# A change to a kernel

A Trainium2 kernel in raw Bass. Each change is traced through the code before it is run; then its result is given, and at the end why.

## The inputs

The reference program's inputs, by name, type and shape:

~~~text
x: float32 [64, 55, 55, 96]
L0_conv_raw_kernel: float32 [96, 25, 25]
L0_conv_bias: float32 [96]
L1_attn_w1: float32 [192, 96]
L1_attn_bn1_gamma: float32 [192]
L1_attn_bn1_beta: float32 [192]
L1_attn_bn1_mean: float32 [192]
L1_attn_bn1_var: float32 [192]
L1_attn_r: float32 [192, 192]
L1_attn_i: float32 [192, 192]
L1_attn_rb: float32 [192]
L1_attn_ib: float32 [192]
L1_attn_w2: float32 [96, 192]
L1_attn_bn2_gamma: float32 [96]
L1_attn_bn2_beta: float32 [96]
L1_attn_bn2_mean: float32 [96]
L1_attn_bn2_var: float32 [96]
L1_ffn_W1: float32 [384, 96]
L1_ffn_b1: float32 [384]
L1_ffn_W2: float32 [96, 384]
L1_ffn_b2: float32 [96]
~~~

## The kernel

This version passes the check below. Parts that the changes do not touch are left out, as marked.

~~~python
from contextlib import ExitStack
import numpy as np
import concourse.bass as bass
from concourse import mybir
ALU = mybir.AluOpType
ACT = mybir.ActivationFunctionType
F32 = mybir.dt.float32
F16 = mybir.dt.float16
F8 = mybir.dt.float8e5
B = 64
R = 55
C = 96
H = 192
HH = H // 2
# ... lines 15 to 18 left out
DIL = 3
BN_EPS = 1e-5
LN_EPS = 1e-5
GR = 6
GC = 19
GP = GR * GC
# ... lines 25 to 32 left out
DEEP = 4
ITEMS = 2 * B
BLK = 3
KINDS = ((0, 18, ((1, 0, 18), (0, 0, 10), (2, 8, 18))),
         (HALO, 10, ((1, 4, 14), (0, 4, 10), (2, 8, 14))))
def conv_items(x):
    cols = [len(range(xr, R, DIL)) for xr in range(DIL)]
    v = np.zeros((2, BLK * GR, GC, C, DIL, 2, B), np.float32)
    for xr in range(DIL):
        for n in range(2):
            v[0, :, :cols[xr], :, xr, n] = x[:, n + 1::DIL, xr::DIL].transpose(1, 2, 3, 0)
            rows = x[:, 0::DIL, xr::DIL].transpose(1, 2, 3, 0)
# ... lines 45 to 49 left out
def conv_bands(raw):
    out = np.zeros((128, C, TROWS, GC), np.float32)
# ... lines 52 to 58 left out
    return np.ascontiguousarray(out.reshape(128, E, EC * TW).transpose(1, 0, 2))
U = 121
S = 25
N = U * S
# ... lines 63 to 74 stand in the diff
KC = 8
TOK = JC * U
AR = 3
# ... lines 78 to 81 left out
GATE = 10
JOIN = 12
MIX = 14
INV = 15
# ... lines 86 to 89 left out
UP = 41
DOWN = 42
FIRST = -9
# ... lines 93 to 100 stand in the diff
def here(n):
    return 0 <= n < CHUNKS
def upto(n):
    return max(0, min(n, CHUNKS))
def transform_constants():
    k1 = 2 * np.arange(SLOTS)[None, :] + np.arange(2)[:, None]
    real = (k1 < KH).astype(float)
    ang = 2 * np.pi * np.arange(U)[:, None, None] * k1[None] / U
    fa = np.stack([np.cos(ang), -np.sin(ang)], axis=1) * real
    fa = fa.reshape(U, M)
    w = np.where(k1 == 0, 0.5, 1.0) * real
    k = k1[:, :, None] + U * np.arange(S)
    th = 2 * np.pi * ((np.arange(S)[:, None, None, None] * k[None]) % N) / N
    co, si = np.cos(th) / R, np.sin(th) / R
    fb = np.zeros((S, 2, 2, PAIRS_K, 2, 2, S))
    ib = np.zeros((2, 2, S, PAIRS_K, S, 2, 2))
    for kk in range(2):
        for p in range(PAIRS_K):
            if not real[kk, p]:
                continue
            c, d = co[:, kk, p], si[:, kk, p]
            fb[:, 0, kk, p, 0, kk], fb[:, 1, kk, p, 0, kk] = c, d
            fb[:, 0, kk, p, 1, kk], fb[:, 1, kk, p, 1, kk] = -d, c
# ... lines 124 to 131 stand in the diff
        def sb(name, shape, dt=F32):
            return ctx.enter_context(nc.sbuf_tensor(name, shape, dt))
        def sem(name):
            return ctx.enter_context(nc.semaphore(name))
        toep = [sb(f"toep{s}", [128, EC, TW]) for s in range(2)]
        xin = [sb(f"xin{s}", [128, CG, DIL, BLK, ITEMS]) for s in range(RING)]
        xo = [[sb(f"xo{k}{s}", [128, KINDS[k][1], R, EC]) for s in range(2)] for k in range(2)]
        cbias = sb("conv_cbias", [128, C])
        unit = sb("unit", [GP, GP])
        ps = [ctx.enter_context(nc.psum_tensor(f"cps{s}", [128, 512], F32)) for s in range(2 * DEEP)]
# ... lines 142 to 151 left out
        PER = EC * DIL
        STEP = CG * DIL
        GK = GP // 16 * 16
        LOADS = 16 * (1 + GP - GK)
# ... lines 156 to 169 left out
        def _(sp):
            def load_taps(e):
                if e >= 2:
                    sp.wait_ge(lat_done, 2 * PER * (e - 1))
                sp.dma_start(toep[e % 2][:, :, :],
                             bands[e].rearrange("p (c t) -> p c t", c=EC)).then_inc(toep_in[e % 2], 16)
            def store(t, n):
                e, k = t // 2, t % 2
                r0, r1 = parts(k)[n]
                if on_dve(t, n):
                    sp.wait_ge(biased[1], 1)
                else:
                    sp.wait_ge(biased[0], biases_before(t, n))
# ... lines 183 to 188 left out
            for t in range(PASSES):
                e, k = t // 2, t % 2
                for g in range(NG):
                    n = t * NG + g
                    if n >= RING:
                        sp.wait_ge(lat_done, STEP * (n - RING + 1))
                    v = xin[n % RING][:, :, :, :, :].rearrange("p c x q i -> p (c x q i)")
                    sp.dma_start(v[0:GK, :], xh[k, e * NG + g, 0:GK]).then_inc(x_in[n % RING], 16)
# ... lines 197 to 208 left out
            for k in range(2):
                for s in range(2):
                    sp.wait_ge(stored[k][s], 32 * len(parts(k)) * E // 2)
        @block.scalar
        def _(act):
            act.dma_start(cbias[:, :], cb.rearrange("(a c) -> a c", a=1).broadcast_to([128, C])).then_inc(cb_in, 16)
            act.dma_start(unit[:, :], identity[0:GP, 0:GP]).then_inc(unit_in, 16)
            for t in range(PASSES):
                e, k = t // 2, t % 2
                o0, rows, _ = KINDS[k]
                if e >= 2:
                    act.wait_ge(stored[k][e % 2], 32 * len(parts(k)) * (e // 2))
                for n in range(PER):
                    m, xr = t * PER + n, n % DIL
# ... lines 223 to 225 left out
                    nc.scalar.activation(xo[k][e % 2][:, :, xr::DIL, n // DIL],
                                         turned_x.rearrange("p (r x) -> p r x", r=rows)[:, :, 0:cols],
                                         ACT.Copy).then_inc(copied, 1)
# ... lines 229 to 235 left out
        def _(pool):
# ... lines 237 to 243 left out
        def _(dve):
            for t in range(PASSES):
                e, k = t // 2, t % 2
                rows = KINDS[k][1]
                for n in range(PER):
                    m, xr = t * PER + n, n % DIL
# ... lines 250 to 253 left out
                    nc.vector.scalar_tensor_tensor(v, lat, 1.0, v, ALU.add, ALU.mult).then_inc(gated, 1)
# ... lines 255 to 258 left out
        def _(pe):
            pe.wait_ge(unit_in, 16)
            for t in range(PASSES):
                e, k = t // 2, t % 2
                o0, _, blocks = KINDS[k]
                if k == 0:
                    pe.wait_ge(toep_in[e % 2], 16 * (e // 2 + 1))
                for n in range(PER):
                    m, c, xr = t * PER + n, n // DIL, n % DIL
                    g = t * NG + c // CG
                    if n % STEP == 0:
                        pe.wait_ge(x_in[g % RING], LOADS * (g // RING + 1))
                    if m >= DEEP:
                        pe.wait_ge(gated, m - DEEP + 1)
                    for i, (q, r0, r1) in enumerate(blocks):
                        at = r0 - GR * q + GR
                        xb = xin[g % RING][0:GP, c % CG, xr, q, :]
                        last = nc.tensor.matmul(ps[2 * (m % DEEP)][:, (r0 - o0) * GC:(r1 - o0) * GC], xb,
                                                toep[e % 2][0:GP, c, at * GC:(at + r1 - r0) * GC],
                                                start=(i == 0), stop=(i == BLK - 1))
                        last = nc.tensor.transpose(ps[2 * (m % DEEP) + 1][:, q * GP:(q + 1) * GP], xb, unit[:, :])
                    last.then_inc(lat_done, 1)
def mixer_stage(nc, x1, p, a_d, g_d, out):
    with ExitStack() as ctx:
        def sb(name, shape, dt=F32):
            return ctx.enter_context(nc.sbuf_tensor(name, shape, dt))
# ... lines 285 to 301 stand in the diff
        b2q = sb("b2q", [U, C], F16)
        tok = [sb(f"tok{s}", [U, E, S, EC]) for s in range(2)]
        toks = [sb(f"toks{s}", [U, JC, C + 1]) for s in range(2)]
# ... lines 305 to 316 stand in the diff
        t8 = t_res[:, :, :].rearrange("p s c -> p (s c)").rearrange("p (e s c) -> p e s c", e=E, s=S)
        ident8 = sb("ident8", [U, U], F8)
# ... lines 319 to 324 left out
        bn = sb("bn", [U, 2 * S, 6])
        mean2 = [sb(f"mean{s}", [U, 2 * S]) for s in range(2)]
        rstd = [sb(f"rstd{s}", [U, 2 * S]) for s in range(2)]
        diff = sb("diff", [U, 2 * S])
        var = sb("var", [U, 2 * S])
        sq = sb("sq", [U, 2 * S])
        ps = ctx.enter_context(nc.psum_tensor("ps", [128, 8, 512], F32))
        with ExitStack() as wctx:
# ... lines 333 to 339 stand in the diff
            gam1 = stage[0:HH, 292:294]
            var1 = stage[0:HH, 294:296]
            gam2 = stage[0:C, 296:297]
            var2 = stage[0:C, 297:298]
# ... lines 344 to 355 stand in the diff
            w_step = wsem("w_step")
            w_scaled = wsem("w_scaled")
# ... lines 358 to 364 stand in the diff
                def ld(dst, src):
# ... lines 366 to 376 stand in the diff
                ld(b2n, p["b2"].rearrange("(a c) -> a c", a=1).broadcast_to([U, C]))
                ld(gam1, p["g1"].rearrange("(a p) -> p a", a=2))
                ld(var1, p["v1"].rearrange("(a p) -> p a", a=2))
                ld(gam2, p["g2"].rearrange("(p a) -> p a", a=1))
                ld(var2, p["v2"].rearrange("(p a) -> p a", a=1))
                for n, k in enumerate(("g1", "be1", "me1", "v1")):
# ... lines 383 to 396 stand in the diff
                steps = [0]
                def then(ins):
                    steps[0] += 1
                    ins.then_inc(w_step, 1)
                    dve.wait_ge(w_step, steps[0])
                nc.vector.memset(stage[:, 320 + FM * C:352 + FM * C], 0.0).then_inc(w_clear, 1)
                dve.wait_ge(w_in, 16 * (LOADS - 1))
                last = None
                for v, n in zip((var1, var2, rows[3], rows2[3]), newton):
                    nc.vector.tensor_scalar(n[0], v, BN_EPS, None, ALU.add)
                nc.vector.tensor_scalar(nrd[:, :], rd[:, :], -1.0, None, ALU.mult).then_inc(w_var, 1)
# ... lines 408 to 426 left out
                then(nc.vector.tensor_tensor(rows2[0], rows2[0], rows2[3], ALU.mult))
                for a in range(2):
                    nc.vector.tensor_scalar(w1n[:, a, :], w1n[:, a, :], gam1[:, a:a + 1], None, ALU.mult)
                then(nc.vector.tensor_scalar(w2n, w2n, gam2, None, ALU.mult))
                then(nc.vector.tensor_reduce(gam1, w1n, mybir.AxisListType.X, ALU.add))
                then(nc.vector.tensor_scalar(gam1, gam1, 1.0 / C, None, ALU.mult))
# ... lines 433 to 436 left out
                nc.vector.tensor_tensor(rows[2], rows[2], rows[0], ALU.mult)
                then(nc.vector.tensor_tensor(rows2[2], rows2[2], rows2[0], ALU.mult))
# ... lines 439 to 466 stand in the diff
                for n in newton:
                    last = nc.scalar.activation(n[1], n[0], ACT.Sqrt)
                last.then_inc(w_root, 1)
            @block.tensor
            def _(pe):
                pe.wait_ge(w_in, 16 * (LOADS - 1))
                pe.wait_ge(w_scaled, 1)
# ... lines 474 to 480 stand in the diff
                                               ident[0:C, 0:C])
                for m in range(FM):
                    for r in range(2):
                        for h in range(2):
                            last = nc.tensor.matmul(ps[64 * h:64 * h + 64, 4 + r, 64 * m:64 * m + 64],
# ... lines 486 to 498 left out
        acol_in = [sem(f"acol_in{q}") for q in range(4)]
        x_done = sem("x_done")
        c_ready = sem("c_ready")
        m_ready = sem("m_ready")
        v_ready = sem("v_ready")
        v_cut = sem("v_cut")
        s_ready = sem("s_ready")
        d_ready = sem("d_ready")
        w2_done = sem("w2_done")
        w2_ready = sem("w2_ready")
        i_done = sem("i_done")
        g_ready = sem("g_ready")
        g_stored = [sem(f"g_stored{q}") for q in range(4)]
# ... lines 512 to 529 left out
        ln_step = sem("ln_step")
        tok_stats = sem("tok_stats")
# ... lines 532 to 542 stand in the diff
            return 0 if k < B else S, 2 * S if 0 <= k - 5 < B else S
        def uses(n, s, r):
# ... lines 545 to 549 left out
        def _(sp):
            def store_rows(n):
                i, (c0, c1) = n // NS, tokens(n)
                for h in range(2):
                    sp.wait_ge(a_ready[h], n + 1)
                sp.dma_start(a_d[i, c0:c1, :, :].rearrange("s m h -> m s h"),
                             arow[n % AR][:, 0:c1 - c0, :]).then_inc(a_stored[n % AR], 16)
            def load_columns(i, q):
                for s in range(AR):
# ... lines 559 to 577 stand in the diff
                    sp.dma_start(grow[m0:m0 + M // 2, c0:c1, :],
                                 g_d[i, c0:c1].rearrange("s m c -> m s c")[m0:m0 + M // 2]).then_inc(grow_in[h], 16)
                if i:
                    sp.wait_ge(t2_ready, (i - 1) * NS + 4 * h + 4)
                sp.dma_start(t8[:, :, c0:c1, :].rearrange("p e s c -> p e (s c)"),
                             x1s[i, :, :, c0:c1, :].rearrange("u e s c -> u e (s c)")).then_inc(res_in[h], 16)
            def load_tokens(k):
                if k >= 2:
                    sp.wait_ge(tok_scaled, (k - 1) * NS)
                sp.dma_start(tok[k % 2][:, :, :, :].rearrange("p e s c -> p e (s c)"),
                             x1s[k].rearrange("u e s c -> u e (s c)")).then_inc(tok_in[k % 2], 16)
            def store_out(n):
                i, (c0, c1) = n // NS, tokens(n)
                sp.wait_ge(o_ready, n + 1)
                sp.dma_start(outs[i, :, c0:c1, :], o_sb[n % OR][:, 0:c1 - c0, :]).then_inc(o_stored[n % OR], 16)
            for g in SLOTS_G:
# ... lines 594 to 608 left out
                if here(g - DOWN - 1):
                    store_out(g - DOWN - 1)
            for s in range(OR):
                sp.wait_ge(o_stored[s], 16 * uses(CHUNKS - 1, s, OR))
        @block.gpsimd
        def _(pool):
            b2 = b2q[:, :].unsqueeze(1).broadcast_to([U, JC, C])
            def cut_value(t):
                pool.wait_ge(v_ready, t + 1)
# ... lines 618 to 625 stand in the diff
                c0, c1 = tokens(n)
                z = z16[n % 2][:, 0:c1 - c0, :]
# ... lines 628 to 634 left out
            def scale(n):
# ... lines 636 to 641 left out
                nc.gpsimd.tensor_tensor(v, tok[k % 2][:, :, c0:c1, :].rearrange("p e j c -> p j e c"), r,
                                        ALU.mult).then_inc(tok_scaled, 1)
            for g in SLOTS_G:
# ... lines 645 to 649 left out
                if here(g - SCALE):
                    scale(g - SCALE)
                if here(g - DOWN):
                    finish(g - DOWN)
        @block.scalar
        def _(act):
            def out_turn2(n):
# ... lines 657 to 659 left out
                    act.wait_ge(f1_done, n - XR + 1)
                nc.scalar.activation(xq[n % XR][:, 0:w * U].rearrange("p (j t) -> p j t", t=U),
# ... lines 662 to 677 stand in the diff
                if t >= 2:
                    act.wait_ge(s_ready, t - 1)
                nc.scalar.activation(gc[t % 2][:, 0:n, :], xr, ACT.Identity, bias=rb[:, hf:hf + 1],
                                     scale=rd[:, hf:hf + 1])
                nc.scalar.activation(xr, xr, ACT.Abs, bias=rb[:, hf:hf + 1],
                                     scale=rd[:, hf:hf + 1]).then_inc(c_ready, 1)
            def relu(n, part):
                s0, s1 = halves(n)[part]
                act.wait_ge(w1_done, 2 * n + part + 1)
                if n:
# ... lines 688 to 705 stand in the diff
                if n >= 2:
                    act.wait_ge(o_ready, n - 1)
                nc.scalar.activation(z16[n % 2][:, 0:w, :].rearrange("p j c -> p (j c)"),
                                     ps[0:U, DOWNP, 0:w * C], ACT.Copy).then_inc(z_ready, 1)
            def out_turn(n):
# ... lines 711 to 714 left out
                nc.scalar.activation(xnt[n % 2][:, 0:w, :],
                                     ps[0:C + 1, TURNED, :].rearrange("p (j t) -> p j t", j=JC)[:, 0:w, 0:U],
                                     ACT.Copy).then_inc(xnt_ready, 1)
            def out_up(n):
# ... lines 719 to 722 left out
                nc.scalar.activation(y16[n % 2][:, :, 0:w], ps[:, MIXP:MIXP + FM, 0:w],
                                     ACT.Copy).then_inc(y16_ready, 1)
# ... lines 725 to 728 left out
            def rows_out(n, part):
                s0, s1 = halves(n)[part]
                c0 = tokens(n)[0]
                act.wait_ge(a_done, 2 * n + part + 1)
                if part == 0 and n >= AR:
                    act.wait_ge(a_stored[n % AR], 16 * (n // AR))
                nc.scalar.activation(arow[n % AR][:, s0 - c0:s1 - c0, :].rearrange("p j h -> p (j h)"),
                                     ps[0:M, ROW, 0:(s1 - s0) * H], ACT.Copy).then_inc(a_ready[part], 1)
# ... lines 737 to 758 stand in the diff
                    out_turn(g - TURN)
                if here(g):
                    relu(g, 1)
                if here(g - UP):
                    out_up(g - UP)
        @block.vector
        def _(dve):
            def then(ins, k, n):
                ins.then_inc(ln_step, 1)
                dve.wait_ge(ln_step, k * LN_STEPS + n)
# ... lines 769 to 792 left out
            def widen_bias(n):
# ... lines 794 to 801 left out
                if n >= 2:
                    dve.wait_ge(f2_done, n - 1)
# ... lines 804 to 818 stand in the diff
                nc.vector.scalar_tensor_tensor(dv, xi, rd[:, hf:hf + 1], gq[t % 2][:, 0:n, :], ALU.mult, ALU.add)
                if t >= 2:
                    dve.wait_ge(d_ready, t - 1)
# ... lines 822 to 831 stand in the diff
                if n >= 2:
                    dve.wait_ge(turned2, n - 1)
                for j in range(c0, c1):
                    last = nc.vector.tensor_scalar(xn2[n % 2][:, j - c0, :], t2[i % 2][:, j, :],
                                                   mean2[k][:, S + j:S + j + 1], rstd[k][:, S + j:S + j + 1],
                                                   ALU.subtract, ALU.mult, saturate=False)
# ... lines 838 to 849 left out
            def residual(n):
# ... lines 851 to 855 left out
                nc.vector.tensor_tensor(t2[i % 2][:, c0:c1, :].rearrange("p j (e c) -> p j e c", e=E),
                                        ps[0:U, ROW, 0:(c1 - c0) * C].rearrange("p (j e c) -> p j e c", e=E, c=EC),
                                        t8[:, :, c0:c1, :].rearrange("p e j c -> p j e c"),
                                        ALU.add).then_inc(t2_ready, 1)
            for g in SLOTS_G:
# ... lines 861 to 866 stand in the diff
                    token_stats(g // NS + 1, c - 1)
                if here(g - RES):
                    result_stats(g - RES)
                if here(g - DOWN):
                    widen_bias(g - DOWN)
                if here(g - JOIN):
# ... lines 873 to 894 stand in the diff
                c0 = tokens(n)[0]
                if part == 0:
# ... lines 897 to 899 left out
                for j in range(s1 - s0):
                    last = nc.tensor.matmul(ps[0:U, WIDE, j * H:(j + 1) * H], xnt[n % 2][:, s0 - c0 + j, :],
                                            w1t[:, :], start=True, stop=True)
                last.then_inc(w1_done, 1)
            def rows(n, part):
                s0, s1 = halves(n)[part]
                pe.wait_ge(hid_ready, 2 * n + part + 1)
                if part:
                    pe.wait_ge(a_ready[0], n + 1)
                    if upto(n - ROWS + 1):
                        pe.wait_ge(t2_ready, upto(n - ROWS + 1))
                elif n:
                    pe.wait_ge(a_ready[1], n)
                nc.tensor.matmul(ps[0:M, ROW, 0:(s1 - s0) * H], fa[:, :],
# ... lines 914 to 942 stand in the diff
                pe.wait_ge(hq_ready, n + 1)
                pe.wait_ge(y16_ready, n + 1)
                if n:
                    pe.wait_ge(z_ready, n)
                for j in range(w):
                    for m in range(FM):
                        last = nc.tensor.matmul(ps[:, DOWNP, C * j:C * (j + 1)],
# ... lines 950 to 952 left out
            def turn(n):
# ... lines 954 to 957 left out
                if upto(n + TURN - TURN2):
                    pe.wait_ge(xq_ready, upto(n + TURN - TURN2))
# ... lines 960 to 963 left out
            def up(n):
                w = (tokens(n)[1] - tokens(n)[0]) * U
                pe.wait_ge(xq_ready, n + 1)
                pe.wait_ge(w2_ready, upto(n + UP - MIX + 1))
                pe.wait_ge(g_ready, upto(n + UP - INV + 1))
# ... lines 969 to 975 left out
            def inverse_rows(n):
# ... lines 977 to 982 left out
                nc.tensor.matmul(ps[0:U, ROW, 0:(c1 - c0) * C], ia[:, :],
                                 grow[:, c0:c1, :].rearrange("p j c -> p (j c)"),
                                 start=True, stop=True).then_inc(ia_done, 1)
            def turn2(n):
                c0, c1 = tokens(n)
                pe.wait_ge(xn2_ready, n + 1)
                pe.wait_ge(xnt_ready, upto(n + TURN2 - TURN + 1))
                if n:
                    pe.wait_ge(xq_ready, n)
                for j in range(c1 - c0):
                    last = nc.tensor.matmul(ps[0:C, TURNED, 128 * j:128 * j + U], xn2[n % 2][:, j, :],
# ... lines 994 to 1011 stand in the diff
                    turn(g - TURN)
                if here(g):
                    widen(g, 1)
                if here(g - ROWS):
                    inverse_rows(g - ROWS)
                if here(g - UP):
                    up(g - UP)
                if here(g - TURN2):
# ... lines 1020 to 1027 left out
def build(nc, p, out):
    x1 = nc.dram_tensor("x1_d", [E, B, R * R, EC], F32).ap()
    a_d = nc.dram_tensor("a_d", [B, S, M, H], F32).ap()
    g_d = nc.dram_tensor("g_d", [B, S, M, C], F32).ap()
# ... lines 1032 to 1052 left out
~~~

## The check

Each version is built for the chip and then run in the instruction-level simulator with its race detector on. The run must end, and the outputs must be finite and agree with the reference within bounds. A version can fail by a data race, a semaphore race, a deadlock, NaN or inf, wrong values, a read of memory that it has not written, or a refusal by the build. The simulator fills memory that was never written with NaN and refuses most reads of bytes that still belong to an earlier tile.

## Change 1, to the kernel above

~~~diff
--- before.py
+++ after.py
@@ -63,12 +63,15 @@
 KH = U // 2 + 1
 PAIRS_K = (KH + 1) // 2
 SLOTS = PAIRS_K + 1
+K2 = 2 * S
+HALF = 64
+TILES = SLOTS // 2
+QG = 8
 M = 4 * SLOTS
 Q = 4 * S
 NS = 8
 CHUNKS = NS * B
 CHUNK = (0, 4, 7, 10, 13, 16, 19, 22, 25)
-MIXED = (0, 4, 8, 12, 16, 20, 24, 28, 31)
 GROUP = (0, 8, 16, 24, 31)
 PART = (0, 5, 10, 15, 20, 25)
 JC = 4
@@ -93,8 +96,8 @@
 LAST = CHUNKS + DOWN + 1
 def tokens(n):
     return CHUNK[n % NS], CHUNK[n % NS + 1]
-def pairs_of(n):
-    return MIXED[n % NS], MIXED[n % NS + 1]
+def mix_of(n):
+    return n % NS // 2, n % 2, 3 if n % NS == NS - 1 else 4
 def halves(n):
     c0, c1 = tokens(n)
     return (c0, c0 + 2), (c0 + 2, c1)
@@ -124,8 +127,15 @@
             c, d = c.T * w[kk, p], d.T * w[kk, p]
             ib[0, kk, :, p, :, 0, kk], ib[0, kk, :, p, :, 1, kk] = c, d
             ib[1, kk, :, p, :, 0, kk], ib[1, kk, :, p, :, 1, kk] = -d, c
-    out = {"c_fa": fa, "c_fb": fb.reshape(Q, PAIRS_K, Q), "c_ib": ib.reshape(Q, PAIRS_K, Q),
-           "c_ia": np.ascontiguousarray(fa.T), "c_id": np.eye(128)}
+    fq = np.zeros((2, HALF, SLOTS, K2))
+    iq = np.zeros((2, HALF, 2, TILES, HALF))
+    for p in range(PAIRS_K):
+        for r in range(2):
+            fq[r, 0:K2, p] = fb[:, :, r, p, :, r].reshape(K2, K2)
+            iq[p % 2, 0:K2, r, p // 2, 0:K2] = ib[:, r, :, p, :, :, r].reshape(K2, K2)
+    rows = fa.T.reshape(2, 2, 4, 2, 2, 2, U)
+    out = {"c_fa": fa, "c_fb": fq.reshape(128, SLOTS, K2), "c_ib": iq.reshape(128, 2, TILES, HALF),
+           "c_ia": rows.transpose(0, 4, 2, 1, 3, 5, 6).reshape(M, U), "c_id": np.eye(128)}
     return {name: np.ascontiguousarray(v.astype(np.float32)) for name, v in out.items()}
 def conv_stage(nc, xh, bands, cb, identity, x1):
     with ExitStack() as ctx:
@@ -285,17 +295,19 @@
         def sem(name):
             return ctx.enter_context(nc.semaphore(name))
         fa = sb("fa", [U, M])
-        fb = sb("fb", [Q, PAIRS_K, Q])
-        ib = sb("ib", [Q, PAIRS_K, Q])
+        fb = sb("fb", [128, SLOTS, K2])
+        ib = sb("ib", [128, 2, TILES, HALF])
         ia = sb("ia", [M, U])
         ident = sb("ident", [128, 128])
         w1t = sb("w1t", [C + 1, H])
-        w2t = sb("w2t", [HH + 1, 2, C])
-        rd = sb("rd", [HH, 2])
-        nrd = sb("nrd", [HH, 2])
-        idg = sb("idg", [HH, 2])
-        rb = sb("rb", [HH, 2])
-        ibias = sb("ibias", [HH, 2])
+        w2t = sb("w2t", [128, 2, C])
+        hot = sb("hot", [128, HALF + K2])
+        wb = sb("wb", [128, C])
+        rd = sb("rd", [128, 2])
+        nrd = sb("nrd", [128, 2])
+        idg = sb("idg", [128, 2])
+        rb = sb("rb", [128, 2])
+        ibias = sb("ibias", [128, 2])
         w1q = sb("w1q", [C, F], F8)
         w2q = sb("w2q", [128, FM, C], F8)
         b1q = sb("b1q", [128, FM])
@@ -305,12 +317,12 @@
         xnt = [sb(f"xnt{s}", [C + 1, JC, U]) for s in range(2)]
         hid = [sb(f"hid{s}", [U, 2, H]) for s in range(2)]
         arow = [sb(f"arow{s}", [M, JC, H]) for s in range(AR)]
-        acol = sb("acol", [Q, PAIRS_K, H])
-        spec = sb("spec", [HH + 1, 2, PAIRS_K, Q])
-        gc = [sb(f"gc{s}", [HH, KC, Q // 2]) for s in range(2)]
-        gq = [sb(f"gq{s}", [HH, KC, Q // 2]) for s in range(2)]
-        gv = [sb(f"gv{s}", [HH, KC, Q // 2]) for s in range(2)]
-        mixed = sb("mixed", [Q, SLOTS, C])
+        acol = sb("acol", [128, PAIRS_K, H])
+        spec = [sb("spec0", [128, 4, 2 * QG, HALF]), sb("spec1", [128, 4, QG, HALF])]
+        gc = [sb(f"gc{s}", [128, 2 * QG, S]) for s in range(2)]
+        gq = [sb(f"gq{s}", [128, 2 * QG, S]) for s in range(2)]
+        gv = [sb(f"gv{s}", [128, 2 * QG, S]) for s in range(2)]
+        mixed = sb("mixed", [128, SLOTS, C])
         grow = sb("grow", [M, S, C])
         t_res = sb("t_res", [U, S, C])
         t2 = [sb(f"t2{s}", [U, S, C]) for s in range(2)]
@@ -333,7 +345,7 @@
             def wsem(name):
                 return wctx.enter_context(nc.semaphore(name))
             w1n = t_res[0:HH, 0:2, :]
-            w2n = t_res[0:C, 2:4, :].rearrange("p a b -> p (a b)")
+            w2n = t_res[0:C, 9:12, :].rearrange("p a b -> p (a b)")[:, 0:256]
             stage = wctx.enter_context(nc.sbuf_tensor("stage", [128, 700], F32))
             m1 = stage[0:128, 320:320 + FM * C].rearrange("p (m c) -> p m c", m=FM)
             b1n = stage[0:128, 288:288 + FM]
@@ -344,12 +356,12 @@
             b8 = wctx.enter_context(nc.sbuf_tensor("b8", [128, C + 4], F8))
             m2 = t_res[0:C, 4:8, :].rearrange("p a b -> p (a b)")
             b2n = t_res[0:U, 8, :]
-            rows = [spec[C:C + 1, 1, 2 * n:2 * n + 2, 0:C] for n in range(4)]
-            rows2 = [spec[C:C + 1, 1, 8 + n, 0:C] for n in range(4)]
+            rows = [grow[C:C + 1, 2 * n:2 * n + 2, :] for n in range(4)]
+            rows2 = [grow[C:C + 1, 8 + n, :] for n in range(4)]
             newton = [[stage[0:HH, 300 + 2 * n:302 + 2 * n] for n in range(2)],
                       [stage[0:C, 304 + n:305 + n] for n in range(2)],
-                      [spec[C:C + 1, 1, 12 + 2 * n:14 + 2 * n, 0:C] for n in range(2)],
-                      [spec[C:C + 1, 1, 16 + n, 0:C] for n in range(2)]]
+                      [grow[C:C + 1, 12 + 2 * n:14 + 2 * n, :] for n in range(2)],
+                      [grow[C:C + 1, 16 + n, :] for n in range(2)]]
             w_in = wsem("w_in")
             w_var = wsem("w_var")
             w_root = wsem("w_root")
@@ -358,7 +370,7 @@
             w_turned = wsem("w_turned")
             w_set = wsem("w_set")
             w_clear = wsem("w_clear")
-            LOADS = 30
+            LOADS = 37
             block = wctx.enter_context(nc.Block())
             @block.sync
             def _(sp):
@@ -366,11 +378,12 @@
                     sp.dma_start(dst, src, allow_slow_non_contiguous=True).then_inc(w_in, 16)
                 ld(fa[:, :], p["c_fa"])
                 ld(fb[:, :, :], p["c_fb"])
-                ld(ib[:, :, :], p["c_ib"])
+                ld(ib[:, :, :, :], p["c_ib"])
                 ld(ia[:, :], p["c_ia"])
                 ld(ident[:, :], p["c_id"])
                 ld(w1n, p["w1"].rearrange("(a p) c -> p a c", a=2))
-                ld(w2n, p["w2"])
+                ld(w2n[:, 0:H], p["w2"])
+                ld(w2n[:, H:256], p["w2"][:, 128:H])
                 ld(m1, p["W1"].rearrange("(m p) c -> p m c", m=FM))
                 ld(m2, p["W2"])
                 ld(b1n, p["b1"].rearrange("(m p) -> p m", m=FM))
@@ -383,14 +396,16 @@
                     ld(rows[n], p[k].rearrange("(o a c) -> o a c", o=1, a=2))
                 for n, k in enumerate(("g2", "be2", "me2", "v2")):
                     ld(rows2[n], p[k].rearrange("(o c) -> o c", o=1))
-                ld(rb[:, :], p["rb"].rearrange("(a p) -> p a", a=2))
-                ld(ibias[:, :], p["ib"].rearrange("(a p) -> p a", a=2))
+                spread = ((0, 128, 0, 0), (0, HALF, 1, 128), (HALF, 128, 1, 128))
+                for dst, k in ((rb, "rb"), (ibias, "ib")):
+                    for p0, p1, a, h in spread:
+                        ld(dst[p0:p1, a:a + 1], p[k][h:h + p1 - p0].rearrange("(p o) -> p o", o=1))
                 for dst, k in ((rd, "r"), (idg, "i")):
                     flat = p[k].rearrange("a b -> (a b)")
-                    for a in range(2):
-                        at = a * HH * (H + 1)
-                        ld(dst[:, a:a + 1],
-                           flat[at:at + (HH - 1) * (H + 1) + 1:H + 1].rearrange("(p o) -> p o", o=1))
+                    for p0, p1, a, h in spread:
+                        at = h * (H + 1)
+                        ld(dst[p0:p1, a:a + 1],
+                           flat[at:at + (p1 - p0 - 1) * (H + 1) + 1:H + 1].rearrange("(p o) -> p o", o=1))
                 sp.wait_ge(w_in, 16 * (LOADS - 1))
             @block.vector
             def _(dve):
@@ -439,28 +454,30 @@
                 nc.vector.tensor_tensor(w1t[C:C + 1, :].rearrange("p (a c) -> p a c", a=2),
                                         rows[1], rows[2], ALU.subtract)
                 then(nc.vector.tensor_tensor(rows2[1], rows2[1], rows2[2], ALU.subtract))
-                nc.vector.tensor_scalar(w2t[C:C + 1, 0, :], rows2[1], 2.0 * R, None, ALU.mult)
+                nc.vector.memset(hot[:, :], 0.0)
+                then(nc.vector.memset(wb[:, :], 0.0))
+                nc.vector.memset(hot[C:C + 1, 0:1], 1.0)
+                nc.vector.tensor_scalar(wb[C:C + 1, :], rows2[1], 2.0 * R, None, ALU.mult)
                 nc.vector.tensor_copy(b8[:, 0:FM], b1n, saturate=False)
                 then(nc.vector.tensor_copy(b8[0:U, 4:4 + C], b2n, saturate=False))
                 nc.vector.tensor_copy(b1q[:, :], b8[:, 0:FM])
                 then(nc.vector.tensor_copy(b2q[:, :], b8[0:U, 4:4 + C]))
                 dve.wait_ge(w_turned, 1)
                 nc.vector.tensor_copy(w1t[0:C, :], ps[0:C, 0, 0:H])
-                nc.vector.tensor_copy(w2t[0:HH, :, :].rearrange("p a c -> p (a c)"), ps[0:HH, 1, 0:2 * C])
+                nc.vector.tensor_copy(w2t[:, :, :].rearrange("p a c -> p (a c)"), ps[:, 1, 0:2 * C])
                 nc.vector.tensor_copy(w1q[:, :].rearrange("p (m r t) -> p r m t", m=FM, r=2),
                                       ps[0:C, 4:6, 0:64 * FM].rearrange("p r (m t) -> p r m t", m=FM), saturate=False)
                 nc.vector.tensor_copy(w2q[:, :, :].rearrange("p m c -> p (m c)"), ps[:, 3, 0:FM * C],
                                       saturate=False)
                 nc.vector.tensor_copy(ident8[:, :], ident[0:U, 0:U], saturate=False)
-                nc.vector.memset(mixed[:, PAIRS_K, :], 0.0)
+                for v in spec:
+                    nc.vector.memset(v[:, :, :, K2:HALF], 0.0)
                 for v in toks:
                     nc.vector.memset(v[:, :, C:C + 1], 1.0)
                 for v in y16:
                     nc.vector.memset(v[:, :, :], 0.0)
                 for v in hq:
                     nc.vector.memset(v[:, :, :], 0.0)
-                then(nc.vector.memset(spec[HH:HH + 1, :, :, :], 0.0))
-                nc.vector.memset(spec[HH:HH + 1, 0, 0, 0:1], 1.0)
             @block.scalar
             def _(act):
                 act.wait_ge(w_var, 1)
@@ -474,7 +491,7 @@
                 pe.wait_ge(w_clear, 1)
                 for a in range(2):
                     nc.tensor.transpose(ps[0:C, 0, a * HH:(a + 1) * HH], w1n[:, a, :], ident[0:HH, 0:HH])
-                    nc.tensor.transpose(ps[0:HH, 1, a * C:(a + 1) * C], w2n[:, a * HH:(a + 1) * HH],
+                    nc.tensor.transpose(ps[:, 1, a * C:(a + 1) * C], w2n[:, a * 128:(a + 1) * 128],
                                         ident[0:C, 0:C])
                 for m in range(FM):
                     last = nc.tensor.transpose(ps[:, 3, m * C:(m + 1) * C], m2[:, m * 128:(m + 1) * 128],
@@ -532,11 +549,17 @@
         t2_stats = sem("t2_stats")
         x1s = x1.rearrange("e b (u s) c -> b u e s c", u=U)
         outs = out.rearrange("b y x c -> b (y x) c").rearrange("b (u s) c -> b u s c", u=U)
-        COL = ps[0:HH, 0:2, :].rearrange("p n (k t) -> p (n k) t", t=128)
-        TURNED, WIDE, ROW, MIXP, INVP, DOWNP = 2, 3, 4, 5, 6, 7
+        TURNED, WIDE, ROW, MIXP, DOWNP = 2, 3, 4, 5, 7
+        AT = (HALF, 128)
+        COL = [ps[:, 0:2, :].rearrange("p n (k t) -> p (n k) t", t=t) for t in AT]
+        MIXC, INVC = 0, 2 * C
         def group(t):
-            q = t % NS // 2
-            return GROUP[q], GROUP[q + 1], GROUP[q + 1] - GROUP[q], t % 2
+            return t % NS // 2, t % 2, 2 * QG // (1 + t % 2)
+        def spectrum(t, ri):
+            q, hf, n = group(t)
+            return spec[hf][:, q, :, ri * S:(ri + 1) * S]
+        def column(t, ri):
+            return COL[t % 2][:, :, ri * S:(ri + 1) * S]
         def mixed_before(t):
             return max(0, (t // NS - 1) * NS + t % NS // 2 * 2 + 2)
         def rounds(k):
@@ -559,19 +582,21 @@
                     sp.wait_ge(a_stored[s], 16 * uses(i * NS + NS - 1, s, AR))
                 if i:
                     sp.wait_ge(x_done, (i - 1) * NS + 2 * q + 2)
-                src = a_d[i].rearrange("s (r p) h -> (s r) p h", p=SLOTS)
-                sp.dma_start(acol[:, GROUP[q]:GROUP[q + 1], :],
-                             src[:, GROUP[q]:GROUP[q + 1], :]).then_inc(acol_in[q], 16)
+                src = a_d[i].rearrange("s (ri r p) h -> r (s ri) p h", ri=2, r=2)
+                for r in range(2):
+                    sp.dma_start(acol[r * HALF:r * HALF + K2, GROUP[q]:GROUP[q + 1], :],
+                                 src[r, :, GROUP[q]:GROUP[q + 1], :]).then_inc(acol_in[q], 16)
             def store_mixed(n):
                 i, q = n // NS, n % NS // 2
                 sp.wait_ge(g_ready, n + 1)
-                p0, p1 = GROUP[q], GROUP[q + 1] if q < 3 else SLOTS
-                sp.dma_start(g_d[i].rearrange("s (r p) c -> (s r) p c", p=SLOTS)[:, p0:p1, :],
-                             mixed[:, p0:p1, :]).then_inc(g_stored[q], 16)
+                dst = g_d[i].rearrange("s (ri j p) c -> j (s ri) p c", ri=2, j=2)
+                for j in range(2):
+                    sp.dma_start(dst[j, :, QG * q:QG * (q + 1), :],
+                                 mixed[j * HALF:j * HALF + K2, QG * q:QG * (q + 1), :]).then_inc(g_stored[q], 16)
             def load_back(i, h):
                 c0, c1 = CHUNK[4 * h], CHUNK[4 * h + 4]
                 for q in range(4):
-                    sp.wait_ge(g_stored[q], 16 * (i + 1))
+                    sp.wait_ge(g_stored[q], 32 * (i + 1))
                 if i:
                     sp.wait_ge(ia_done, (i - 1) * NS + 4 * h + 4)
                 for m0 in (0, M // 2):
@@ -618,8 +643,8 @@
                 v = gv[t % 2][:, 0:group(t)[2], :]
                 nc.gpsimd.tensor_scalar(v, v, 0.0, None, ALU.max).then_inc(v_cut, 1)
             def add_sum(t):
-                p0, p1, n, hf = group(t)
-                sv = spec[0:HH, hf, p0:p1, 0:Q // 2]
+                n = group(t)[2]
+                sv = spectrum(t, 0)
                 pool.wait_ge(m_ready, t + 1)
                 nc.gpsimd.tensor_tensor(sv, sv, gc[t % 2][:, 0:n, :], ALU.add).then_inc(s_ready, 1)
             def finish(n):
@@ -662,16 +687,15 @@
                                      ps[0:C, TURNED, :].rearrange("p (j t) -> p j t", j=JC)[:, 0:w, 0:U],
                                      ACT.Copy, saturate=False).then_inc(xq_ready, 1)
             def gate_value(t):
-                n, hf = group(t)[2:]
+                _, hf, n = group(t)
                 act.wait_ge(x_done, t + 1)
                 if t >= 2:
                     act.wait_ge(v_ready, t - 1)
-                nc.scalar.activation(gq[t % 2][:, 0:n, :], COL[:, 0:n, 0:Q // 2], ACT.Identity,
+                nc.scalar.activation(gq[t % 2][:, 0:n, :], column(t, 0), ACT.Identity,
                                      bias=ibias[:, hf:hf + 1], scale=idg[:, hf:hf + 1])
             def gate_sum(t):
-                p0, p1, n, hf = group(t)
-                sv = spec[0:HH, hf, p0:p1, 0:Q // 2]
-                xr, xi = COL[:, 0:n, 0:Q // 2], COL[:, 0:n, Q // 2:Q]
+                _, hf, n = group(t)
+                sv, xr, xi = spectrum(t, 0), column(t, 0), column(t, 1)
                 if mixed_before(t):
                     act.wait_ge(w2_done, mixed_before(t))
                 nc.scalar.activation(sv, xi, ACT.Abs, scale=idg[:, hf:hf + 1])
@@ -688,18 +712,21 @@
                     act.wait_ge(a_done, 2 * n - 1 + part)
                 nc.scalar.activation(hid[part][:, 0:s1 - s0, :].rearrange("p j h -> p (j h)"),
                                      ps[0:U, WIDE, 0:(s1 - s0) * H], ACT.Relu).then_inc(hid_ready, 1)
+            def place(n):
+                q, r, _ = mix_of(n)
+                return mixed[0:HALF + K2, QG * q + 4 * r:QG * q + 4 * r + 4, :]
+            def both(c0):
+                return ps[0:HALF + K2, MIXP:MIXP + 2, c0:c0 + 2 * C].rearrange("p n (a c) -> p n a c", a=2)
             def out_mix(n):
-                p0, p1 = pairs_of(n)
                 act.wait_ge(w2_done, n + 1)
                 if n >= NS:
-                    act.wait_ge(g_stored[n % NS // 2], 16 * (n // NS))
-                nc.scalar.activation(mixed[:, p0:p1, :].rearrange("p k c -> p (k c)"),
-                                     ps[0:Q, MIXP, 0:(p1 - p0) * C], ACT.Copy).then_inc(w2_ready, 1)
+                    act.wait_ge(g_stored[n % NS // 2], 32 * (n // NS))
+                nc.scalar.activation(place(n).rearrange("p (a j) c -> p j a c", j=2), both(MIXC),
+                                     ACT.Copy).then_inc(w2_ready, 1)
             def out_inverse(n):
-                p0, p1 = pairs_of(n)
                 act.wait_ge(i_done, n + 1)
-                nc.scalar.activation(mixed[:, p0:p1, :].rearrange("p k c -> p (k c)"),
-                                     ps[0:Q, INVP, 0:(p1 - p0) * C], ACT.Copy).then_inc(g_ready, 1)
+                nc.scalar.activation(place(n).rearrange("p (a b) c -> p b a c", b=2), both(INVC),
+                                     ACT.Copy).then_inc(g_ready, 1)
             def out_down(n):
                 w = tokens(n)[1] - tokens(n)[0]
                 act.wait_ge(f2_done, n + 1)
@@ -737,22 +764,22 @@
             for g in SLOTS_G:
                 if here(g - TURN2 - 1):
                     out_turn2(g - TURN2 - 1)
-                if here(g - GATE):
-                    gate_value(g - GATE)
                 if here(g - 1):
                     rows_out(g - 1, 1)
                 if here(g):
                     relu(g, 0)
+                if here(g - MIX):
+                    out_mix(g - MIX)
+                if here(g - GATE):
+                    gate_value(g - GATE)
+                if here(g):
+                    rows_out(g, 0)
+                if here(g - INV):
+                    out_inverse(g - INV)
                 if here(g - GATE):
                     gate_sum(g - GATE)
                 if g % NS == 6 and 0 <= (g + 2) // NS < B + 5:
                     root((g + 2) // NS)
-                if here(g - MIX):
-                    out_mix(g - MIX)
-                if here(g):
-                    rows_out(g, 0)
-                if here(g - INV):
-                    out_inverse(g - INV)
                 if here(g - DOWN):
                     out_down(g - DOWN)
                 if here(g - TURN):
@@ -804,15 +831,14 @@
                 dve.wait_ge(relu_ready, n + 1)
                 nc.vector.tensor_copy(q[:, :, 0:w], y[:, :, 0:w], saturate=False).then_inc(hq_ready, 1)
             def join(t):
-                p0, p1, n, hf = group(t)
-                dv = spec[0:HH, hf, p0:p1, Q // 2:Q]
+                n = group(t)[2]
+                dv = spectrum(t, 1)
                 dve.wait_ge(v_cut, t + 1)
                 nc.vector.scalar_tensor_tensor(dv, dv, 0.0, gv[t % 2][:, 0:n, :],
                                                ALU.max, ALU.subtract).then_inc(d_ready, 1)
             def value(t):
-                p0, p1, n, hf = group(t)
-                xi = COL[:, 0:n, Q // 2:Q]
-                dv = spec[0:HH, hf, p0:p1, Q // 2:Q]
+                _, hf, n = group(t)
+                xi, dv = column(t, 1), spectrum(t, 1)
                 dve.wait_ge(c_ready, t + 1)
                 if mixed_before(t):
                     dve.wait_ge(w2_done, mixed_before(t))
@@ -822,10 +848,9 @@
                 nc.vector.scalar_tensor_tensor(gv[t % 2][:, 0:n, :], xi, nrd[:, hf:hf + 1], gq[t % 2][:, 0:n, :],
                                                ALU.mult, ALU.add).then_inc(v_ready, 1)
             def larger(t):
-                p0, p1, n, hf = group(t)
-                sv = spec[0:HH, hf, p0:p1, 0:Q // 2]
+                sv = spectrum(t, 0)
                 dve.wait_ge(c_ready, t + 1)
-                nc.vector.tensor_tensor(sv, COL[:, 0:n, 0:Q // 2], sv, ALU.max).then_inc(m_ready, 1)
+                nc.vector.tensor_tensor(sv, column(t, 0), sv, ALU.max).then_inc(m_ready, 1)
             def normalise(n):
                 i, (c0, c1) = n // NS, tokens(n)
                 k = (i + 5) % 2
@@ -861,6 +886,9 @@
                 k, c = (g + 2) // NS, g % NS
                 if here(g - RES):
                     residual(g - RES)
+                if here(g - GATE - 1):
+                    value(g - GATE - 1)
+                    larger(g - GATE - 1)
                 if c == 6 and 0 <= k < B + 5:
                     variance(k)
                 if 1 <= c <= 5 and 0 <= g // NS + 1 < B:
@@ -873,22 +901,28 @@
                     join(g - JOIN)
                 if here(g - NORM):
                     normalise(g - NORM)
-                if here(g - GATE):
-                    value(g - GATE)
-                    larger(g - GATE)
                 if c == 6 and 0 <= k < B + 5:
                     inverse_root(k)
         @block.tensor
         def _(pe):
             def columns(t):
-                p0, _, n, hf = group(t)
-                pe.wait_ge(acol_in[t % NS // 2], 16 * (t // NS + 1))
+                q, hf, _ = group(t)
+                pe.wait_ge(acol_in[t % NS // 2], 32 * (t // NS + 1))
                 if t:
                     pe.wait_ge(v_ready, t)
                     pe.wait_ge(m_ready, t)
-                for p in range(n):
-                    last = nc.tensor.matmul(COL[:, p, 0:Q], acol[:, p0 + p, hf * HH:(hf + 1) * HH],
-                                            fb[:, p0 + p, :], start=True, stop=True)
+                for k in range(QG):
+                    l, j = (k, 0) if hf == 0 else (k // 4 * 4 + k % 2 * 2 + k // 2 % 2, k % 2)
+                    p = QG * q + l
+                    if p == PAIRS_K:
+                        continue
+                    for r in range(2):
+                        for h in range(2 - hf):
+                            at = HALF * (h + j)
+                            c0 = k * HALF if hf == 0 else (l // 4 * 2 + l % 2) * 128
+                            last = nc.tensor.matmul(ps[at:at + HALF, r, c0:c0 + K2],
+                                                    acol[HALF * r:HALF * r + K2, p, HALF * (h + 2 * hf):HALF * (h + 2 * hf) + HALF],
+                                                    fb[HALF * r:HALF * r + K2, p, :], start=True, stop=True)
                 last.then_inc(x_done, 1)
             def widen(n, part):
                 s0, s1 = halves(n)[part]
@@ -914,29 +948,45 @@
                                  hid[part][:, 0:s1 - s0, :].rearrange("p j h -> p (j h)"),
                                  start=True, stop=True).then_inc(a_done, 1)
             def mix(n):
-                p0, p1 = pairs_of(n)
-                tiles = n // NS * NS + n % NS // 2 * 2 + 2
-                pe.wait_ge(s_ready, tiles)
-                pe.wait_ge(d_ready, tiles)
+                q, r, tiles = mix_of(n)
+                ready = n // NS * NS + n % NS // 2 * 2 + 2
+                pe.wait_ge(s_ready, ready)
+                pe.wait_ge(d_ready, ready)
                 if n:
                     pe.wait_ge(w2_ready, n)
                 if upto(n + MIX - UP):
                     pe.wait_ge(y16_ready, upto(n + MIX - UP))
-                for p in range(p0, p1):
-                    o = ps[0:Q, MIXP, (p - p0) * C:(p - p0 + 1) * C]
-                    nc.tensor.matmul(o, spec[0:HH + 1, 0, p, :], w2t[0:HH + 1, 0, :], start=True, stop=False)
-                    last = nc.tensor.matmul(o, spec[0:HH, 1, p, :], w2t[0:HH, 1, :], start=False, stop=True)
+                wide = spec[0][:, q, :, :].rearrange("p k t -> p (k t)")
+                for a in range(tiles):
+                    at = (QG * r + 2 * a) * HALF
+                    nc.tensor.matmul(ps[0:HALF + K2, MIXP + a % 2, MIXC + a // 2 * C:MIXC + (a // 2 + 1) * C],
+                                     wide[:, at:at + HALF + K2], w2t[:, 0, :],
+                                     start=(a < 2), stop=False, skip_group_check=True)
+                if n % NS == 0:
+                    nc.tensor.matmul(ps[0:HALF + K2, MIXP, MIXC:MIXC + C], hot[:, :], wb[:, :],
+                                     start=False, stop=False, skip_group_check=True)
+                for a in range(tiles):
+                    j = a % 2
+                    for b in range(2):
+                        last = nc.tensor.matmul(ps[HALF * b:HALF * b + K2, MIXP + j, MIXC + a // 2 * C:MIXC + (a // 2 + 1) * C],
+                                                spec[1][HALF * j:HALF * j + HALF, q, QG // 2 * r + a // 2 * 2 + b, 0:K2],
+                                                w2t[HALF * j:HALF * j + HALF, 1, :],
+                                                start=False, stop=True, skip_group_check=True)
                 last.then_inc(w2_done, 1)
             def inverse(n):
-                p0, p1 = pairs_of(n)
+                q, r, tiles = mix_of(n)
                 pe.wait_ge(w2_ready, n + 1)
                 if n:
                     pe.wait_ge(g_ready, n)
                 if upto(n + INV - UP):
                     pe.wait_ge(y16_ready, upto(n + INV - UP))
-                for p in range(p0, p1):
-                    last = nc.tensor.matmul(ps[0:Q, INVP, (p - p0) * C:(p - p0 + 1) * C], ib[:, p, :],
-                                            mixed[:, p, :], start=True, stop=True)
+                for a in range(tiles):
+                    j = a % 2
+                    for b in range(2):
+                        last = nc.tensor.matmul(ps[HALF * j:HALF * j + HALF, MIXP + b, INVC + a // 2 * C:INVC + (a // 2 + 1) * C],
+                                                ib[HALF * b:HALF * b + K2, r, 4 * q + a, :],
+                                                mixed[HALF * b:HALF * b + K2, QG * q + 4 * r + a, :],
+                                                start=True, stop=True, skip_group_check=True)
                 last.then_inc(i_done, 1)
             def down(n):
                 w = tokens(n)[1] - tokens(n)[0]
@@ -994,18 +1044,18 @@
                                             ident8[:, :], start=True, stop=True)
                 last.then_inc(turned2, 1)
             for g in SLOTS_G:
-                if here(g - GATE):
-                    columns(g - GATE)
                 if here(g - 1):
                     rows(g - 1, 1)
                 if here(g):
                     widen(g, 0)
                 if here(g - MIX):
                     mix(g - MIX)
+                if here(g - GATE):
+                    columns(g - GATE)
+                if here(g - INV):
+                    inverse(g - INV)
                 if here(g):
                     rows(g, 0)
-                if here(g - INV):
-                    inverse(g - INV)
                 if here(g - DOWN):
                     down(g - DOWN)
                 if here(g - TURN):
~~~

### Trace

1. Hunks in order.
- Constants: K2=50, HALF=64, TILES=16, QG=8; `MIXED` and `pairs_of` give way to `mix_of`.
- Tables: `c_fb`, `c_ib` and `c_ia` are relaid.
- SBUF: `fb`, `ib`, `w2t`, `rd`/`nrd`/`idg`/`rb`/`ibias`, `acol`, `spec`, `gc`/`gq`/`gv` and `mixed` change shape; `hot` and `wb` are new.
- Setup: `w2n` moves within `t_res`; `rows`, `rows2` and `newton` move to `grow`; LOADS goes 30 to 37; memsets and transposes change.
- PSUM: `INVP` (bank 6) disappears; mix uses banks 5 and 6 at columns 0:192, inverse banks 5 and 6 at columns 192:384.
- SP: two DMAs per `acol_in` and `g_stored` step, with waits by 32.
- Pool, ACT, DVE: views change. ACT order becomes out_mix, gate_value, rows_out, out_inverse, gate_sum; value/larger move one slot later on DVE.
- PE: columns, mix and inverse are rewritten; order is mix, columns, inverse, rows(g,0).

2. LOADS. Fifteen single loads, one extra `w2n` load and eight row loads give 24. `rb` and `ibias` take three each (30), `rd` and `idg` three each (36). The wait is 16*(37-1), so it matches. `w2n` is 256 wide in slots 9:12 of `t_res` (288 elements), clear of `m2` at 4:8 and `b2n` at 8.

3. Space. `spec` was 24800 bytes and is now 16384+8192=24576. `fb` falls from 12400 to 6400, `ib` from 12400 to 8192. `hot` and `wb` add 840. The total shrinks.

4. Forward layout. M is (ri, r, p). `"s (ri r p) h -> r (s ri) p h"` has s stride 128*H and ri stride 64*H, so (s ri) merges to 50 rows. `fq` rows are (s, ri), columns (ri, s), and agree. With hf=0, channels 64h land on partitions 64h. With hf=1, k=0..7 gives l=0,2,1,3,4,6,5,7, with j=k%2 and column slot l//4*2+l%2. Row tile r writes only bank r, so different row tiles never share a bank, which the Trainium skill's PSUM page asks for.

5. Does the skipped p=31 leave NaN in COL? At q=3, k=7 the columns 448:498 of banks 0 and 1 were written at q=2. For hf=1, columns 384:434 on the upper half were written earlier too. Stale but finite; `iq` rows for p=31 are zero.

6. Mix algebra. Tile a takes `wide[:, at:at+114]`, two pairs of 64 columns, whose columns 50:64 are zeroed by the `spec` memset. The second matmul uses `spec[1]` at 4r+a//2*2+b on half j=a%2, where columns put pair l=2a+b. Flags: a=0 starts bank 5, a=1 bank 6; a=2,3 find cleared bits and overwrite; everything after accumulates. No inverse matmul comes between, since PE matmuls keep program order. `hot`/`wb` add the DC bias to partition 0 at n%8==0. Both are written in setup.

7. Inverse algebra. Mixed slot 8q+4r+a, half b, meets `ib[64b.., r, 4q+a]`, which is pair 2(4q+a)+b. Output half j, bank b, column a//2 goes to slot 2(a//2)+b. The store makes M = (ri, j, 8q+4r+2a'+b), and `transpose(0,4,2,1,3,5,6)` gives exactly (ri, j, q, kk, a', b). With three tiles at n%8==7, the missing tile copies finite leftovers against zero `ia` rows. Values agree.

8. Semaphores by 32. `acol_in[q]` gets 32 per image and the reload waits x_done of 2q+1, so both DMAs are always counted in full. `g_stored` is likewise 32 per image in `load_back` and `out_mix`.

9. Deadlock. At ACT slot g, out_mix(g-14) needs mix; gate_value(g-10) needs columns, after mix on PE; columns need v_ready g-10, from value(g-11) at the head of DVE slot g, whose c_ready comes from ACT slot g-1. rows_out(g,0) needs rows(g,0), after inverse(g-15), whose w2_ready g-14 is met in slot g-1. No cycle is visible; the Pool loop head and `residual` are left out.

10. Banks 5 and 6 now serve two chains. First question: can mix(n) at slot g=n+14 write while out_inverse(n-2) of ACT slot g-1 reads? mix waits `w2_ready, n`, too early by itself. But PE runs rows(g-1,1) first, which waits hid_ready 2g, given by relu(g-1,1) after out_inverse in ACT slot g-1. Past the last chunk, `y16_ready` >= n-27 comes from out_up in slot g-1, also after it. Ordered.

11. Second question: can inverse(n-1), same slot g, write while out_mix(n) reads? Take g=20: mix(6), columns(10), inverse(5). ACT runs out_mix(6) after w2_done 7, reading `ps[0:114, 5:7, 0:192]` and then posting w2_ready 7. inverse(5) waits:
- `pe.wait_ge(w2_ready, n + 1)` = 6, met by out_mix(5) in slot 19;
- `pe.wait_ge(g_ready, n)` = 5, met by out_inverse(4) in slot 19;
- upto(5+15-41)=0, no y16 wait.
Then it writes `ps[64j:64j+64, 5+b, 192:384]`.

12. Does columns(10) between them close it? It waits acol_in, v_ready 10 and m_ready 10. value(9) waits c_ready 10 from gate_sum(9) in ACT slot 19, older w2_done and d_ready counts; larger(9) waits the same c_ready. None of these follows out_mix(6) in ACT slot 20. The wait of rows(20,0) now stands after inverse, and asks only a_ready[1] 20, posted before out_mix in any case. A late trip with n>=28 has y16_ready g-41, from out_up(g-42) in slot g-1: also earlier than out_mix(n). The first pair is g=15: inverse(0) against out_mix(1), with w2_ready 1 enough.

13. The columns are disjoint, but the bank and quadrants are the same. The PSUM page states that a TensorE write and a ScalarE read on one bank and quadrant collide even at disjoint columns, and asks for guards by bank. In the old code inverse wrote `INVP`, bank 6, while out_mix read bank 5, so w2_ready n sufficed. The merge took that separation away and added no wait.

14. Weighing. Layout, counts, space and values hold. The one open place is inverse(n-1) on banks 5 and 6 beside out_mix(n), present in nearly every slot from g=15. The forecast is a PSUM bank conflict between the PE write and the ACT read; a pass would require the detector to look at bytes alone.

Verdict before the run: it fails with a data race (chance of passing: 30 in 100).

### Result

The version failed with a data race.

~~~text
PsumBankConflict: PSUM bank conflict (core 0): PE WRITE(ps) and the earlier Activation READ(ps) both use PSUM bank 5, partitions 0-31, and nothing orders them: the earlier instruction is Activation instruction #684 and engine PE is only synchronized with Activation instructions through #681.
Prior Instruction I-20316 : ACT Activation wait:S[w2_done]>=2 out=[dt.float32@mixed_set+384:[[3072, 114], [96, 2], [192, 2], [1, 96]]] in=[dt.float32@ps_set+2560:[[4096, 114], [512, 2], [1, 192]], 0, 1, 0] func=ActivationFunctionType.Copy  update:S[w2_ready]++1
Current Instruction I-57137 :  PE Matmult wait:S[w2_ready]>=1 out=[dt.float32@ps_set+2752:[[4096, 64], [1, 96]]] in=[dt.float32@mixed_set:[[3072, 50], [1, 96]], dt.float32@ib_set:[[2048, 50], [1, 64]]] start_tensor_calc=True stop_tensor_calc=True tile_size=(64, 64) tile_position=(0, 0) 
~~~

## Trying a fix

Steps 11 to 13 found this: instruction #684 is `out_mix(1)` (w2_done 2) reading from ps 2560; the PE write at 2752 is `inverse(0)`, waiting w2_ready 1. `inverse(n)` follows `mix(n + 1)`, so it must wait w2_ready n + 2, capped by `upto`.

~~~diff
--- before.py
+++ after.py
@@ -976,5 +976,5 @@
             def inverse(n):
                 q, r, tiles = mix_of(n)
-                pe.wait_ge(w2_ready, n + 1)
+                pe.wait_ge(w2_ready, upto(n + INV - MIX + 1))
                 if n:
                     pe.wait_ge(g_ready, n)
~~~

The wait now covers the `out_mix` of the same slot, the last reader of banks 5 and 6 before the inverse writes. No cycle appears: `out_mix` stands before `gate_value` and `rows_out(g, 0)` on ACT and needs only the finished mix and an old store. At n = 511 `upto` caps the count at 512, which is posted. The next mix is held by hid_ready or y16_ready. A fault in values or in left-out lines could still show, but none is visible. Chance of passing: 85 in 100.

The patched version passed the check.

The run confirms the raised count: `inverse(n)` now waits for the `out_mix` issued beside it, and the forecast held (the patched version was not run on a chip). This cures the fault at its source. Matmuls keep program order on PE, so those behind `inverse(n - 1)` now come after `out_mix(n)` too. The patch gives up the overlap of `inverse(n - 1)` with `out_mix(n)`, and keeps the merged banks and the new layout.

## Why change 1 failed

The rule comes from the message and from the Trainium skill's PSUM page: a TensorE write beside a ScalarE read of one bank and quadrant raises an error and mostly corrupts the read, even at disjoint columns. Before the change `INVP` kept the two chains in different banks, so the older count was enough. A chip run could be harmed when the two overlap (not run).

The trace in hindsight. The forecast was right, by the real cause. Steps 11 to 13 decided it, and step 12 covers the first pair of the run, `inverse(0)` against `out_mix(1)`.

Step 12 is false in "asks only a_ready[1] 20": `rows(20,0)` also waits `hid_ready` for 2*20+0+1 = 41. That comes from `relu(20,0)`, which stands before `out_mix(6)` on ACT, so the finding stands. Step 1 is false where it moves all of `newton` to `grow`: the first two of its four entries stay in `stage`.

The recounts agree: 36 loads before the wait, 24576 bytes for `spec`, 840 for `hot` and `wb`. Step 9 rested partly on left-out lines, as it said; step 8's 32 per image rests on the unprinted calls of `load_columns` and `store_mixed`. Step 10 holds: the patched version leaves the waits of `mix` as they were and passes. The result settles step 14's doubt: the detector objects by bank, not by bytes.

To carry over. When a change brings the accesses of two engines into one PSUM bank and 32-partition quadrant, check for each pair that could overlap that a wait orders one after the other, even where their columns are disjoint.
